# Splitting the last tile's final layernorm output between the Scalar and Vector engines, with the matching store wait and output order

A Trainium2 kernel in raw Bass, reviewed for correctness before it was run.

## The reference

~~~python
import numpy as np
import jax
import jax.numpy as jnp
def _softmax(x, axis=-1):
    return jax.nn.softmax(x, axis=axis)
def _gelu(x):
    return jax.nn.gelu(x, approximate=True)
def _silu(x):
    return jax.nn.silu(x)
def _sigmoid(x):
    return jax.nn.sigmoid(x)
def _layernorm(x, axis=-1, eps=1e-05):
    m = jnp.mean(x, axis=axis, keepdims=True)
    v = jnp.var(x, axis=axis, keepdims=True)
    return (x - m) / jnp.sqrt(v + eps)
def _scatter_add(tgt, idx, src, axis=0):
    return tgt.at[idx].add(src)
def _segment_sum(src, seg, n):
    return jax.ops.segment_sum(src, seg, n)
kernel_name = 'mk_seq_postln_d1_jaxref_r4_28171b'
def setup_inputs(seed: int=0):
    np.random.seed(seed)
    _w = jnp.asarray
    def _L0_attn_setup():
        import jax, jax.numpy as jnp
        import numpy as np
        ETA = 0.01
        ALPHA = 0.95
        THRESHOLD = 1.0
        B, S, IN, OUT = (4, 512, 512, 512)
        def _reference_tuple_inner(x, W, target_W, delta_W):
            y = jnp.einsum('bsi,oi->bso', x, W + delta_W)
            predicted = jnp.einsum('bsi,oi->bso', x, target_W)
            teach = y - predicted
            surprise = jnp.mean(jnp.linalg.norm(teach, axis=-1))
            denom = jnp.float32(B * S)
            delta = jnp.einsum('bso,bsi->oi', teach, x) / denom
            new_delta_W = jnp.where(surprise > THRESHOLD, ALPHA * delta_W + ETA * delta, delta_W)
            return (y, new_delta_W)
        key = jax.random.key(seed)
        k1, k2, k3, k4 = jax.random.split(key, 4)
        bound = 1.0 / np.sqrt(IN)
        x = jax.random.normal(k1, (B, S, IN), dtype=jnp.float32)
        W = jax.random.uniform(k2, (OUT, IN), jnp.float32, -bound, bound)
        target_W = jax.random.uniform(k3, (OUT, IN), jnp.float32, -bound, bound)
        delta_W = 0.01 * jax.random.normal(k4, (OUT, IN), dtype=jnp.float32)
        return {'x': x, 'W': W, 'target_W': target_W, 'delta_W': delta_W}
    _L0_attn_in = _L0_attn_setup()
    def _L0_ffn_setup():
        import jax, jax.numpy as jnp
        import numpy as np
        TARGET_SPARSITY = 0.9
        LN_EPS = 1e-05
        def ternary_quant(W):
            scale = jnp.mean(jnp.abs(W))
            q = jnp.clip(jnp.round(W / (scale + 1e-08)), -1.0, 1.0) * scale
            return W + jax.lax.stop_gradient(q - W)
        def layernorm(x, gamma, beta):
            mu = jnp.mean(x, axis=-1, keepdims=True)
            var = jnp.var(x, axis=-1, keepdims=True)
            return (x - mu) * jax.lax.rsqrt(var + LN_EPS) * gamma + beta
        key = jax.random.key(seed)
        ks = jax.random.split(key, 3)
        B, S, D, N = (4, 512, 512, 2048)
        x = jax.random.normal(ks[0], (B, S, D), dtype=jnp.float32)
        W_syn = jax.random.normal(ks[1], (N, D), dtype=jnp.float32) * (1.0 / np.sqrt(D))
        b_syn = jnp.zeros((N,), dtype=jnp.float32)
        W_out = jax.random.normal(ks[2], (D, N), dtype=jnp.float32) * (1.0 / np.sqrt(N))
        b_out = jnp.zeros((D,), dtype=jnp.float32)
        gamma = jnp.ones((D,), dtype=jnp.float32)
        beta = jnp.zeros((D,), dtype=jnp.float32)
        return {'x': x, 'W_syn': W_syn, 'b_syn': b_syn, 'W_out': W_out, 'b_out': b_out, 'gamma': gamma, 'beta': beta}
    _L0_ffn_in = _L0_ffn_setup()
    _d = {'L0_attn_x': _L0_attn_in['x'], 'L0_attn_W': _L0_attn_in['W'], 'L0_attn_target_W': _L0_attn_in['target_W'], 'L0_attn_delta_W': _L0_attn_in['delta_W'], 'L0_ffn_W_syn': _L0_ffn_in['W_syn'], 'L0_ffn_b_syn': _L0_ffn_in['b_syn'], 'L0_ffn_W_out': _L0_ffn_in['W_out'], 'L0_ffn_b_out': _L0_ffn_in['b_out'], 'L0_ffn_gamma': _L0_ffn_in['gamma'], 'L0_ffn_beta': _L0_ffn_in['beta']}
    _x0 = _d['L0_attn_x']
    _d['L0_attn_x'] = jax.random.normal(jax.random.fold_in(jax.random.key(seed), 1), (8, 512, 512), dtype=_x0.dtype)
    del _x0
    return _d
def reference(L0_attn_x, L0_attn_W, L0_attn_target_W, L0_attn_delta_W, L0_ffn_W_syn, L0_ffn_b_syn, L0_ffn_W_out, L0_ffn_b_out, L0_ffn_gamma, L0_ffn_beta):
    def _L0_attn_ref(x, W, target_W, delta_W):
        import jax, jax.numpy as jnp
        import numpy as np
        ETA = 0.01
        ALPHA = 0.95
        THRESHOLD = 1.0
        B, S, IN, OUT = (4, 512, 512, 512)
        def _reference_tuple_inner(x, W, target_W, delta_W):
            y = jnp.einsum('bsi,oi->bso', x, W + delta_W)
            predicted = jnp.einsum('bsi,oi->bso', x, target_W)
            teach = y - predicted
            surprise = jnp.mean(jnp.linalg.norm(teach, axis=-1))
            denom = jnp.float32(B * S)
            delta = jnp.einsum('bso,bsi->oi', teach, x) / denom
            new_delta_W = jnp.where(surprise > THRESHOLD, ALPHA * delta_W + ETA * delta, delta_W)
            return (y, new_delta_W)
        return _reference_tuple_inner(x, W, target_W, delta_W)[0]
    def _L0_ffn_ref(x, W_syn, b_syn, W_out, b_out, gamma, beta):
        import jax, jax.numpy as jnp
        import numpy as np
        TARGET_SPARSITY = 0.9
        LN_EPS = 1e-05
        def ternary_quant(W):
            scale = jnp.mean(jnp.abs(W))
            q = jnp.clip(jnp.round(W / (scale + 1e-08)), -1.0, 1.0) * scale
            return W + jax.lax.stop_gradient(q - W)
        def layernorm(x, gamma, beta):
            mu = jnp.mean(x, axis=-1, keepdims=True)
            var = jnp.var(x, axis=-1, keepdims=True)
            return (x - mu) * jax.lax.rsqrt(var + LN_EPS) * gamma + beta
        B, S, D = x.shape
        N = W_syn.shape[0]
        x_flat = x.reshape(-1, D)
        z = x_flat @ ternary_quant(W_syn).T + b_syn
        k = max(1, int(N * (1.0 - TARGET_SPARSITY)))
        topv, _ = jax.lax.top_k(z, k)
        thresh = topv[:, -1:]
        hidden = jnp.where(z >= thresh, jax.nn.relu(z), 0.0)
        out = hidden @ ternary_quant(W_out).T + b_out
        out = out.reshape(B, S, D)
        return layernorm(x + out, gamma, beta)
    x = L0_attn_x
    x = _layernorm(x + _L0_attn_ref(x, L0_attn_W, L0_attn_target_W, L0_attn_delta_W), axis=-1)
    x = _layernorm(x + _L0_ffn_ref(x, L0_ffn_W_syn, L0_ffn_b_syn, L0_ffn_W_out, L0_ffn_b_out, L0_ffn_gamma, L0_ffn_beta), axis=-1)
    return x
_drawn_inputs = setup_inputs
def setup_inputs(seed=0):
    import zlib
    import numpy as np
    out = dict(_drawn_inputs(seed))
    spreads = {'L0_ffn_b_syn': (0.0, 0.1),
     'L0_ffn_b_out': (0.0, 0.1),
     'L0_ffn_gamma': (1.0, 0.2),
     'L0_ffn_beta': (0.0, 0.1)}
    factors = {}
    for name, (base, spread) in spreads.items():
        noise = np.random.default_rng([zlib.crc32(name.encode()), seed]).standard_normal(out[name].shape)
        drawn = base * np.exp(spread * noise) if base else spread * noise
        out[name] = jnp.asarray(drawn.astype(out[name].dtype))
    for name, factor in factors.items():
        out[name] = (out[name] * factor).astype(out[name].dtype)
    return out
~~~

## The kernel before

This version passed the check below.

Parts that the change does not touch are left out, as marked.

~~~python
import concourse.bass as bass
from concourse import mybir
from contextlib import ExitStack
FP32 = mybir.dt.float32
FP16 = mybir.dt.float16
I32 = mybir.dt.int32
ALU = mybir.AluOpType
ACT = mybir.ActivationFunctionType
AX = mybir.AxisListType.X
P = 128
TOK, D, N = 4096, 512, 2048
TILES = TOK // P
PAIRS = TILES // 2
KD = D // P
KN = N // P
QB = 4
HALF = N // 2
NZ = 256
BANK = 512
TOPK = max(1, int(N * (1.0 - 0.9)))
LN_EPS = 1e-5
H_LIMIT = 16384.0
X_SCALE = 512.0
U_SCALE = X_SCALE * X_SCALE
VAR_EPS = LN_EPS * X_SCALE * X_SCALE
SS_SCALE = 1.0 / D ** 3
ROUNDS = 5
SPREAD = 1.2945
MIDDLE = TOPK - 4.5
SIGN_MID = 2 * MIDDLE - N
SLOPE = 0.9 / (2 * N * 0.1755)
DAMP = 0.4
GATE = 8.5
LOWEST = -3.0e38
EARLY, BETWEEN = 30, 8
LATE = {31: 8, 32: 18}
L_SEL, L_MM3, L_LN2, L_OUT = 2, 3, 4, 4
A_X, A_LN1, A_MM1 = 1, 3, 3
LAST = TILES - 1 + L_OUT
ZS, XS, OS = 6, 8, 3
TAIL = 4
def live(t):
    return 0 <= t < TILES
def upto(t):
    return min(max(t + 1, 0), TILES)
def postln_kernel(nc, x, xT, wT, dwT, w_synT, b_syn, w_outT, b_out, gamma, beta, out):
    ctx = ExitStack()
    with ctx:
        def sb(name, shape, dt=FP32):
            return ctx.enter_context(nc.sbuf_tensor(name, shape, dt))
        def pb(name, shape, dt=FP32):
            return ctx.enter_context(nc.psum_tensor(name, shape, dt))
        def sem(name):
            return ctx.enter_context(nc.semaphore(name))
        def wait(eng, s, value):
            if value > 0:
                eng.wait_ge(s, value)
        t_syn = sb("t_syn", [P, KD, N], FP16)
        t_out = sb("t_out", [P, KN, D], FP16)
        weff = sb("weff", [P, KD, D])
        bias_z = sb("bias_z", [P, N])
        vecs = sb("vecs", [P, 3, D])
        bout_s, gamma_s, beta_s = vecs[:, 0, :], vecs[:, 1, :], vecs[:, 2, :]
        ones = sb("ones", [P, P])
        place = sb("place", [P, 8])
# ... lines 66 to 77 left out
        junk_ln = sb("junk_ln", [P, 3, D], FP16)
        y_sb = sb("y_sb", [P, 2, D])
        sums = sb("sums", [P, 2, 2])
        nmean = sb("nmean", [P, 2, 2])
        ss = sb("ss", [P, 2, 3])
        var = sb("var", [P, 2, 3])
        rs = sb("rs", [P, 2, 3])
        b3 = sb("b3", [P, 2])
        t_col = sb("t_col", [P, 2, ROUNDS])
        base = sb("base", [P, 2])
# ... lines 88 to 109 left out
        u_ps = pb("u_ps", [P, BANK])
        o_ps = [pb(f"o_ps{k}", [P, BANK]) for k in range(OS)]
        neg_syn = hT[:, 0, 0, :, :].rearrange("p k t -> p (k t)")
        neg_out = hT[:, 1, 1, :, :].rearrange("p k t -> p (k t)")
# ... lines 114 to 117 left out
        dw_in = w_sb[:, :].rearrange("p (k n) -> p k n", k=KD)
        ident = y_sb[:, 0, 0:P]
        x_loaded = [sem(f"x_loaded{j}") for j in range(2)]
        weff_loaded = [sem(f"weff_loaded{h}") for h in range(2)]
# ... lines 122 to 180 left out
        v_made = sem("v_made")
        y_ready = sem("y_ready")
        def ln_no(s):
            return s + A_LN1 + 1
        def count_no(t, r):
# ... lines 186 to 191 left out
        def parts(t):
            return [slice(0, HALF), slice(HALF, N)] if t == TILES - 1 else [slice(0, N)]
        def chunks(cut):
            return slice(cut.start // P, cut.stop // P)
        def flag_at(t):
            if t < OS:
                return o_ps[t][0:1, 0:1]
            return z_ps[0:1, 1, 0:1]
        block = ctx.enter_context(nc.Block())
        @block.sync
        def _(sp):
# ... lines 203 to 206 left out
            def load(pair):
                j = pair % 2
                wait(sp, u_ready, 2 * pair - 2)
                sp.dma_start(xT_sb[:, j, :, :], xT_v[:, :, pair * 2 * P:(pair + 1) * 2 * P]).then_inc(x_loaded[j], 16)
            def load_out(k):
                dst = out_in[k].rearrange("p (c d) -> p c d", d=D)
                sp.dma_start(dst, outw_v[:, QB * k:QB * (k + 1), :]).then_inc(out_loaded[k], 16)
            wT_v, dwT_v = (a.rearrange("(k p) n -> p k n", p=P) for a in (wT, dwT))
            for h in range(2):
                sp.dma_start(weff[:, 2 * h:2 * h + 2, :], wT_v[:, 2 * h:2 * h + 2, :]).then_inc(weff_loaded[h], 16)
                sp.dma_start(dw_in[:, 2 * h:2 * h + 2, :], dwT_v[:, 2 * h:2 * h + 2, :]).then_inc(weff_loaded[h], 16)
            load(0)
            sp.dma_start(b_in[:, :], b_syn.rearrange("(p a) -> p a", p=P)).then_inc(b_loaded, 16)
            for k in range(KD):
                sp.dma_start(syn_in[k], syn_v[:, k, :]).then_inc(syn_loaded[k], 16)
            def transpose_x(t):
                j = t % 2
                sp.wait_ge(x_hi, t + 1)
                sp.wait_ge(x_lo, t + 1)
                wait(sp, z_ready, 2 * t - 2)
                sp.dma_start_transpose(out=xhT[:, j, :, :], in_=xh[:, j, :, :].rearrange("p h d -> p (h d)"))\
                    .then_inc(xT_done[j], 16)
            def transpose_hi(t):
                j = t % 2
                sp.wait_ge(h_checked, t + 1)
                for i, cut in enumerate(parts(t)):
                    sp.wait_ge(h_hi, t + 1 + i)
                    wait(sp, m3_done, t - 1)
                    sp.dma_start_transpose(out=hT[:, j, 0, chunks(cut), :], in_=hh[:, j, 0, cut]).then_inc(hiT[j][i], 16)
            def transpose_lo(t):
                j = t % 2
                for i, cut in enumerate(parts(t)):
                    sp.wait_ge(h_lo, t + 1 + i)
                    wait(sp, m3_done, t - 1)
                    sp.dma_start_transpose(out=hT[:, j, 1, chunks(cut), :], in_=hh[:, j, 1, cut]).then_inc(loT[j][i], 16)
            def store(t):
                j = t % 2
                sp.wait_ge(y_ready, t + 1)
                sp.dma_start(out_v[:, t:t + 1, :], y_sb[:, j:j + 1, :]).then_inc(stored[j], 16)
            transpose_x(0)
            sp.dma_start(bias_z[:, :], b_syn.rearrange("(a n) -> a n", a=1).broadcast_to([P, N]))\
                .then_inc(bsyn_loaded, 16)
            load(1)
            load_out(0)
            load_out(1)
            load_out(2)
            transpose_x(1)
            load_out(3)
            for k, src in enumerate((b_out, gamma, beta)):
                sp.dma_start(vecs[:, k, :], src.rearrange("(a n) -> a n", a=1).broadcast_to([P, D])).then_inc(vec_loaded, 16)
            load(2)
            for s in range(1, LAST + 2):
                if s % 2 and (s + 5) // 2 < PAIRS:
                    load((s + 5) // 2)
                if live(s + A_X):
                    transpose_x(s + A_X)
                if live(s - L_SEL):
                    transpose_hi(s - L_SEL)
                    transpose_lo(s - L_SEL)
                if live(s - 1 - L_OUT):
                    store(s - 1 - L_OUT)
            for j in range(2):
                sp.wait_ge(stored[j], 16 * (TILES // 2))
        @block.gpsimd
        def _(pool):
            g = nc.gpsimd
            made = 0
            for ap, value in ((ident, 0.0), (ones[:, :], 1.0), (cst[:, 0:3], -0.5), (cst[:, 3:4], 0.5),
                              (sums[:, :, :], 0.0), (ss[:, :, :], 0.0), (nmean[:, :, :], 0.0)):
                g.memset(ap, value).then_inc(pool_setup, 1)
                made += 1
# ... lines 278 to 287 left out
            def sigma():
                pool.wait_ge(sigma_var, 1)
                g.tensor_tensor(start[:, 0:1], sc[:, 14:15], cst[:, 3:4], ALU.pow).then_inc(sigma_step, 1)
                pool.wait_ge(sigma_step, 1)
                g.tensor_scalar(start[:, 1:2], start[:, 0:1], SPREAD, sc[:, 17:18], ALU.mult, ALU.add).then_inc(sigma_step, 1)
                g.tensor_scalar(start[:, 2:3], start[:, 0:1], -SLOPE, None, ALU.mult).then_inc(sigma_step, 1)
                pool.wait_ge(sigma_step, 3)
                g.tensor_scalar(start[:, 3:4], start[:, 2:3], SIGN_MID, start[:, 1:2], ALU.mult, ALU.add).then_inc(sigma_step, 1)
                g.tensor_scalar(start[:, 4:5], start[:, 2:3], SIGN_MID, None, ALU.mult).then_inc(sigma_step, 1)
                pool.wait_ge(sigma_step, 5)
            def mean_r(t):
                pool.wait_ge(r_made, t + 1)
                wait(pool, centred, t - 1)
                g.tensor_scalar(nmean[:, 0, t % 2:t % 2 + 1], sums[:, 0, t % 2:t % 2 + 1], -1.0 / D, None, ALU.mult)\
                    .then_inc(r_mean, 1)
            def mean_v(t):
                pool.wait_ge(v_made, t + 1)
                wait(pool, b3_ready, t - 1)
                g.tensor_scalar(nmean[:, 1, t % 2:t % 2 + 1], sums[:, 1, t % 2:t % 2 + 1], -1.0 / D, None, ALU.mult)\
                    .then_inc(v_mean, 1)
            def scales(s):
                j, a, l, e = s % 2, s + A_LN1, s - L_MM3, s - L_OUT
                wait(pool, sq_done[0], upto(a))
                wait(pool, sq_done[1], upto(l))
                wait(pool, sq_done[2], upto(e))
                g.tensor_scalar(var[:, j, :], ss[:, j, :], SS_SCALE, VAR_EPS, ALU.mult, ALU.add).then_inc(ln_var, 1)
                pool.wait_ge(ln_var, ln_no(s))
                g.tensor_tensor(rs[:, j, :], var[:, j, :], cst[:, 0:3], ALU.pow).then_inc(rs_ready, 1)
                if live(e):
                    pool.wait_ge(rs_ready, ln_no(s))
                    pool.wait_ge(v_mean, e + 1)
                    g.tensor_tensor(b3[:, j:j + 1], nmean[:, 1, e % 2:e % 2 + 1], rs[:, j, 2:3], ALU.mult).then_inc(b3_ready, 1)
            def add_bout(t):
                pool.wait_ge(x1_ready, t + 1)
                wait(pool, r_made, t - 1)
                g.tensor_tensor(x1b[:, t % 2, :], x1s[:, t % XS, :], bout_s, ALU.add).then_inc(x1b_made, 1)
            def add_beta(t):
                wait(pool, v_made, t - 1)
                g.tensor_tensor(x1g[:, t % 2, :], x1s[:, t % XS, :], beta_s, ALU.add).then_inc(x1g_made, 1)
            steps_made = [0]
            def step(ins):
# ... lines 329 to 331 left out
            def second_base(t):
                pool.wait_ge(t_first, t + 1)
                g.tensor_tensor(base[:, t % 2:t % 2 + 1], t_col[:, t % 2, 1:2], start[:, 4:5], ALU.add).then_inc(base_made, 1)
            def update(t, r):
                j = t % 2
# ... lines 337 to 363 left out
                g.tensor_scalar(t_col[:, j, r + 1:r + 2], move, slope[:, j, r:r + 1], t_col[:, j, r:r + 1],
                                ALU.mult, ALU.add).then_inc(updated[r - 2], 1)
                pool.wait_ge(updated[r - 2], t + 1)
            scales(-3)
# ... lines 368 to 391 left out
        def _(act):
            a_ = nc.scalar
            def sum_syn(k, i, n):
                act.wait_ge(syn_loaded[k], 16)
                wait(act, abs_summed, i - 1)
                a_.activation(junk[:, i % 2, 0:n], syn_in[k][:, 0:n], ACT.Abs, accum_out=psyn[:, k:k + 1]).then_inc(abs_summed, 1)
            def sign_syn(i):
                c, k = divmod(i, KD)
                act.wait_ge(scaled, 1)
                wait(act, t_syn_made, i - 3)
                a_.activation(side[i % 4], syn_in[k][:, c * HALF:(c + 1) * HALF], ACT.Sign, bias=sc[:, 2:3])\
                    .then_inc(over, 1)
            def sum_out(k):
                act.wait_ge(out_loaded[k], 16)
                act.wait_ge(nnz_summed, 1)
                act.wait_ge(abs_summed, 2 + k)
                a_.activation(junk[:, k % 2, :], out_in[k], ACT.Abs, accum_out=pout[:, k:k + 1]).then_inc(abs_summed, 1)
            def sum_nnz():
                act.wait_ge(t_syn_made, KD)
                act.wait_ge(abs_summed, 2)
                a_.activation(junk[:, 0, 0:KD * NZ].rearrange("p (k n) -> p k n", k=KD), t_syn[:, :, 0:NZ], ACT.Square,
                              accum_out=nsyn[:, :]).then_inc(nnz_summed, 1)
            def square1(s, t):
                act.wait_ge(u_ready, t + 1)
                wait(act, ln_var, ln_no(s - 2))
                wait(act, sq_done[0], t)
                a_.activation(junk_ln[:, 0, :], u_ps[:, :], ACT.Square, scale=D / X_SCALE,
                              accum_out=ss[:, s % 2, 0:1]).then_inc(sq_done[0], 1)
            def square2(s, t):
                act.wait_ge(r_made, t + 1)
                wait(act, ln_var, ln_no(s - 2))
                wait(act, sq_done[1], t)
                a_.activation(junk_ln[:, 1, :], o_ps[t % OS][:, :], ACT.Square, bias=sums[:, 0, t % 2:t % 2 + 1], scale=-float(D),
                              accum_out=ss[:, s % 2, 1:2]).then_inc(sq_done[1], 1)
            def square3(s, t):
                act.wait_ge(v_made, t + 1)
                wait(act, ln_var, ln_no(s - 2))
                wait(act, sq_done[2], t)
                a_.activation(junk_ln[:, 2, :], o_ps[t % OS][:, :], ACT.Square, bias=sums[:, 1, t % 2:t % 2 + 1], scale=-float(D),
                              accum_out=ss[:, s % 2, 2:3]).then_inc(sq_done[2], 1)
            def count(t, r):
                j = t % 2
                if r == 0:
# ... lines 435 to 438 left out
                    at = start[:, 1:2]
                else:
                    at = t_col[:, j, r:r + 1]
                    if r == 1:
                        act.wait_ge(t_first, t + 1)
                    elif r == 2:
                        act.wait_ge(t_second, t + 1)
                    else:
                        act.wait_ge(updated[r - 3], t + 1)
                    if r == ROUNDS - 1:
                        wait(act, selected, t - 1)
                n = count_no(t, r)
                wait(act, counted, n - 2)
                a_.activation(junk[:, n % 2, :], z_sb[:, t % ZS, :], ACT.Sign, bias=at, scale=-1.0,
                              accum_out=signs[:, j, r:r + 1]).then_inc(counted, 1)
            def first_step(t):
                act.wait_ge(counted, count_no(t, 0))
                a_.activation(t_col[:, t % 2, 1:2], signs[:, t % 2, 0:1], ACT.Identity,
                              bias=start[:, 3:4], scale=start[:, 2:3]).then_inc(t_first, 1)
            def second_step(t):
                act.wait_ge(counted, count_no(t, 1))
                act.wait_ge(base_made, t + 1)
                a_.activation(t_col[:, t % 2, 2:3], signs[:, t % 2, 1:2], ACT.Identity,
                              bias=base[:, t % 2:t % 2 + 1], scale=start[:, 2:3]).then_inc(t_second, 1)
            def ln1_out(s, t):
                act.wait_ge(rs_ready, ln_no(s))
                wait(act, x1g_made, t - XS + 1)
                a_.activation(x1s[:, t % XS, :], u_ps[:, :], ACT.Copy, scale=rs[:, s % 2, 0:1]).then_inc(x1_ready, 1)
            def hi_x(t):
                act.wait_ge(x1_ready, t + 1)
                wait(act, xT_done[t % 2], 16 * (t // 2))
                a_.activation(xh[:, t % 2, 0, :], x1s[:, t % XS, :], ACT.Copy).then_inc(x_hi, 1)
            def ln3_out(s, t):
                act.wait_ge(b3_ready, t + 1)
                wait(act, stored[t % 2], 16 * (t // 2))
                a_.activation(y_sb[:, t % 2, :], o_ps[t % OS][:, :], ACT.Identity, bias=b3[:, s % 2:s % 2 + 1],
                              scale=rs[:, s % 2, 2:3]).then_inc(y_ready, 1)
            def hi_h(t):
                wait(act, h_lo, t - 1)
                wait(act, hiT[t % 2][0], 16 * (t // 2))
                for i, cut in enumerate(parts(t)):
                    act.wait_ge(h_made, t + 1 + i)
                    a_.activation(hh[:, t % 2, 0, cut], w_sb[:, cut], ACT.Copy, scale=sc[:, 6:7]).then_inc(h_hi, 1)
            square1(-3, 0)
            ln1_out(-3, 0)
            hi_x(0)
            sum_syn(2, 0, N)
            sum_syn(3, 1, HALF)
            square1(-2, 1)
            sign_syn(0)
            sign_syn(1)
            sign_syn(2)
            ln1_out(-2, 1)
            hi_x(1)
            sign_syn(3)
            sign_syn(4)
            sum_nnz()
            for i in range(5, 8):
                sign_syn(i)
            sum_out(0)
            square1(-1, 2)
            sum_out(1)
            count(0, 0)
            first_step(0)
            ln1_out(-1, 2)
            hi_x(2)
            count(0, 1)
            second_step(0)
            square1(0, 3)
            count(0, 2)
            ln1_out(0, 3)
            count(0, 3)
            hi_x(3)
            for s in range(1, LAST + 1):
                l, e, a = s - L_MM3, s - L_OUT, s + A_LN1
                if live(s):
                    count(s, 0)
                if s == TILES:
                    count(s - 1, 4)
                if live(l):
                    square2(s, l)
                if live(a):
                    square1(s, a)
                if live(s):
                    first_step(s)
                if live(s - 1) and 1 < s < TILES:
                    count(s - 1, 4)
                if live(s):
                    count(s, 1)
                    second_step(s)
                if s == 1:
                    count(0, 4)
                if live(s):
                    count(s, 2)
                if live(a):
                    ln1_out(s, a)
                if s == TILES:
                    ln3_out(s, e)
                if live(s - 1):
                    hi_h(s - 1)
                if live(s):
                    count(s, 3)
                if live(a):
                    hi_x(a)
                if live(l):
                    square3(s + 1, l)
                if live(e) and s != TILES:
                    ln3_out(s, e)
        @block.vector
        def _(dve):
            v = nc.vector
            nstep = [0]
            def link(ins):
                nstep[0] += 1
                ins.then_inc(setup_step, 1)
                dve.wait_ge(setup_step, nstep[0])
            def syn_weights(i):
                c, k = divmod(i, KD)
                below_lo = neg_syn[:, (i % 2) * HALF:(i % 2 + 1) * HALF]
                wait(dve, t_syn_made, i - 1)
                link(v.tensor_scalar(below_lo, syn_in[k][:, c * HALF:(c + 1) * HALF], sc[:, 2:3], -1.0, ALU.is_lt, ALU.mult))
                dve.wait_ge(over, i + 1)
                v.tensor_tensor(t_syn[:, k, c * HALF:(c + 1) * HALF], side[i % 4], below_lo, ALU.max).then_inc(t_syn_made, 1)
            def first_weights(h):
                ks = range(2 * h, 2 * h + 2)
                dve.wait_ge(weff_loaded[h], 32)
                for k in ks:
                    v.scalar_tensor_tensor(weff[:, k, :], weff[:, k, :], 1.0, dw_in[:, k, :], ALU.mult, ALU.add,
                                           accum_out=wsum[:, k:k + 1]).then_inc(setup_step, 1)
                nstep[0] += 2
                dve.wait_ge(setup_step, nstep[0])
                dve.wait_ge(consts_made, 1)
                for k in ks:
                    at = weff[:, k, k * P:(k + 1) * P]
                    v.tensor_tensor(at, at, ident, ALU.add).then_inc(setup_step, 1)
                nstep[0] += 2
                link(v.tensor_scalar(wmean[:, 2 * h:2 * h + 2], wsum[:, 2 * h:2 * h + 2], 1.0, -U_SCALE / D, ALU.add, ALU.mult))
                for k in ks:
                    v.tensor_scalar(weff[:, k, :], weff[:, k, :], U_SCALE, wmean[:, k:k + 1], ALU.mult, ALU.add)\
                        .then_inc(weff_made, 1)
            def sum_syn(k, n0, i):
# ... lines 580 to 582 left out
            def first_sums():
                dve.wait_ge(b_loaded, 16)
                v.tensor_reduce(part[:, 1:2], b_in[:, :], AX, ALU.add).then_inc(setup_step, 1)
                nstep[0] += 1
                link(v.tensor_tensor(b_sq[:, :], b_in[:, :], b_in[:, :], ALU.mult))
                link(v.tensor_reduce(part[:, 2:3], b_sq[:, :], AX, ALU.add))
            def syn_scale():
                dve.wait_ge(abs_summed, 2)
                v.tensor_reduce(part[:, 0:1], psyn[:, :], AX, ALU.add).then_inc(part_summed, 1)
                dve.wait_ge(sums_ready, 1)
                link(v.tensor_scalar(sc[:, 0:1], o_ps[0][:, 0:1], 1.0 / (N * D), None, ALU.mult))
                link(v.tensor_scalar(sc[:, 1:2], sc[:, 0:1], 1e-8, 0.5, ALU.add, ALU.mult))
                v.tensor_scalar(sc[:, 2:3], sc[:, 1:2], -1.0, None, ALU.mult).then_inc(scaled, 1)
                dve.wait_ge(scaled, 1)
                v.tensor_copy(sc[:, 16:17], o_ps[0][:, 2:3]).then_inc(b_norm2, 1)
                link(v.tensor_scalar(sc[:, 17:18], o_ps[0][:, 1:2], 1.0 / N, None, ALU.mult))
            def scaling():
                dve.wait_ge(b_norm, 1)
                link(v.scalar_tensor_tensor(sc[:, 4:5], sc[:, 0:1], float(D), sc[:, 3:4], ALU.mult, ALU.add))
                link(v.tensor_scalar(sc[:, 4:5], sc[:, 4:5], 1e-20, None, ALU.max))
                link(v.tensor_scalar(sc[:, 5:6].bitcast(I32), sc[:, 4:5].bitcast(I32), 0x7F800000, None,
# ... lines 604 to 615 left out
            def spread_out():
                dve.wait_ge(sums_ready, 2)
                v.scalar_tensor_tensor(sc[:, 14:15], o_ps[1][:, 0:1], sc[:, 15:16], sc[:, 12:13], ALU.mult, ALU.add)\
                    .then_inc(sigma_var, 1)
            def sum_out(k):
# ... lines 621 to 623 left out
            def out_part():
                dve.wait_ge(abs_summed, 4)
                v.tensor_reduce(part_out[:, :], pout[:, :], AX, ALU.add).then_inc(part_summed, 1)
            def out_scale():
                dve.wait_ge(sums_ready, 3)
                link(v.tensor_scalar(sc[:, 8:9], o_ps[2][:, 0:1], 1.0 / (N * D), None, ALU.mult))
                link(v.tensor_scalar(sc[:, 9:10], sc[:, 8:9], 1e-8, 0.5, ALU.add, ALU.mult))
                link(v.tensor_scalar(sc[:, 10:11], sc[:, 9:10], -1.0, None, ALU.mult))
                link(v.tensor_scalar(sc[:, 11:12], sc[:, 5:6], sc[:, 8:9], X_SCALE / H_LIMIT, ALU.mult, ALU.mult))
# ... lines 633 to 640 left out
            def lo_h(t):
                j = t % 2
                wait(dve, loT[j][0], 16 * (t // 2))
                for i, cut in enumerate(parts(t)):
                    dve.wait_ge(h_hi, t + 1 + i)
                    v.scalar_tensor_tensor(hh[:, j, 1, cut], w_sb[:, cut], sc[:, 6:7], hh[:, j, 0, cut], ALU.mult,
                                           ALU.subtract).then_inc(h_lo, 1)
            def below(t):
# ... lines 649 to 657 left out
            def select(t):
# ... lines 659 to 661 left out
                dve.wait_ge(counted, count_no(t, 4))
                v.tensor_scalar(pick[:, j, :], place[:, :], said, None, ALU.is_equal, ALU.add,
                                accum_out=hit[:, j:j + 1]).then_inc(thr_made, 1)
                dve.wait_ge(thr_made, 2 * t + 1)
# ... lines 666 to 669 left out
            def evac(t, c):
# ... lines 671 to 677 left out
                v.scalar_tensor_tensor(z_sb[:, t % ZS, c * HALF:(c + 1) * HALF], z_ps[:, c, :], sc[:, 7:8],
                                       bias_z[:, c * HALF:(c + 1) * HALF], ALU.mult, ALU.add).then_inc(z_evac, 1)
            def lo_x(t):
                j = t % 2
# ... lines 682 to 684 left out
            def hidden(t):
                dve.wait_ge(thr_made, 2 * t + 2)
                for i, cut in enumerate(parts(t)):
                    z = z_sb[:, t % ZS, cut]
                    v.scalar_tensor_tensor(w_sb[:, cut], z, thr[:, t % 2:t % 2 + 1], z, ALU.is_ge, ALU.mult).then_inc(h_made, 1)
                    if i == 0:
                        general(t)
# ... lines 692 to 704 left out
                    with dve.Fori(0, full):
                        v.max(out=m8[:, j, :], in_=w_sb[:, :])
                        dve.drain()
                        v.match_replace(out=w_sb[:, :], in_to_replace=m8[:, j, :], in_values=w_sb[:, :],
                                        imm_value=LOWEST)
                        dve.drain()
                    v.max(out=m8[:, j, :], in_=w_sb[:, :])
                    dve.drain()
                    v.tensor_scalar(thr[:, j:j + 1], m8[:, j, last:last + 1], 0.0, None, ALU.max)
                    dve.drain()
                    v.scalar_tensor_tensor(w_sb[:, :], z, thr[:, j:j + 1], z, ALU.is_ge, ALU.mult)
                    dve.drain()
                    v.tensor_scalar(hh[:, j, 0, :], w_sb[:, :], sc[:, 6:7], None, ALU.mult)
                    dve.drain()
                dve.sem_inc(h_checked, 1)
            def centre(t):
                dve.wait_ge(r_mean, t + 1)
                dve.wait_ge(sq_done[1], t + 1)
                if t == 0:
                    dve.wait_ge(vecs_made, 1)
                v.scalar_tensor_tensor(o_ps[t % OS][:, :], o_ps[t % OS][:, :], nmean[:, 0, t % 2:t % 2 + 1], gamma_s,
                                       ALU.add, ALU.mult).then_inc(centred, 1)
            def add_v(s, t):
                dve.wait_ge(centred, t + 1)
                dve.wait_ge(rs_ready, ln_no(s - 1))
                dve.wait_ge(x1g_made, t + 1)
                wait(dve, v_mean, t - 1)
                wait(dve, sq_done[2], t - 1)
                v.scalar_tensor_tensor(o_ps[t % OS][:, :], o_ps[t % OS][:, :], rs[:, (s - 1) % 2, 1:2], x1g[:, t % 2, :],
                                       ALU.mult, ALU.add, accum_out=sums[:, 1, t % 2:t % 2 + 1]).then_inc(v_made, 1)
            def add_r(t):
                dve.wait_ge(m3_done, t + 1)
                dve.wait_ge(x1b_made, t + 1)
                wait(dve, r_mean, t - 1)
                wait(dve, sq_done[1], t - 1)
                v.scalar_tensor_tensor(o_ps[t % OS][:, :], o_ps[t % OS][:, :], sc[:, 11:12], x1b[:, t % 2, :],
                                       ALU.mult, ALU.add, accum_out=sums[:, 0, t % 2:t % 2 + 1]).then_inc(r_made, 1)
            first_weights(0)
            first_weights(1)
            first_sums()
            sum_syn(0, 0, 0)
            lo_x(0)
            sum_syn(1, 0, 1)
            sum_syn(3, HALF, KD)
            syn_scale()
            for i in range(3):
                syn_weights(i)
            spread()
            syn_weights(3)
            lo_x(1)
            for i in range(4, 7):
                syn_weights(i)
            spread_out()
            evac(0, 0)
            syn_weights(7)
            evac(0, 1)
            scaling()
            sum_out(2)
            evac(1, 0)
            sum_out(3)
            out_part()
# ... lines 766 to 770 left out
            top8(0)
            out_weights(1)
            select(0)
            lo_x(3)
            evac(2, 0)
            hidden(0)
            scale_vecs()
            evac(2, 1)
            out_weights(2)
            lo_h(0)
            out_weights(3)
            for s in range(3, LAST + 1):
                f, l, d, a = s - L_SEL, s - L_MM3, s - L_LN2, s + A_X
                if s == 3:
                    evac(s, 0)
                if live(f):
                    below(f)
                    top8(f)
                if live(a):
                    lo_x(a)
                if live(f):
                    select(f)
                if live(d) and f != TILES - 1:
                    centre(d)
                if live(f):
                    hidden(f)
                if f == TILES - 1:
                    centre(d)
                if live(d):
                    add_v(s, d)
                if live(s) and s > 3:
                    evac(s, 0)
                if live(f):
                    lo_h(f)
                if live(s):
                    evac(s, 1)
                if live(l):
                    add_r(l)
        @block.tensor
        def _(pe):
            mm = nc.tensor.matmul
            def mm1(t):
                j = (t // 2) % 2
                pe.wait_ge(x_loaded[j], 16 * (t // 4 + 1))
                wait(pe, x1_ready, t)
                for k in range(KD):
                    if t == 0:
                        pe.wait_ge(weff_made, k + 1)
                    last = mm(u_ps[:, :], xT_sb[:, j, k, (t % 2) * P:(t % 2 + 1) * P], weff[:, k, :],
                              start=k == 0, stop=k == KD - 1)
                last.then_inc(u_ready, 1)
            def mm2(t, c):
                j = t % 2
                if c == 0:
                    pe.wait_ge(xT_done[j], 16 * (t // 2 + 1))
                if c == 1 and OS <= t - L_SEL:
                    pe.wait_ge(flag_read, t - L_SEL + 1)
                wait(pe, z_evac, 2 * t + c - 1)
                for k in range(KD):
                    if t == 0:
                        pe.wait_ge(t_syn_made, c * KD + k + 1)
                    for h in range(2):
                        for b in range(HALF // BANK):
                            n0 = c * HALF + b * BANK
                            last = mm(z_ps[:, c, b * BANK:(b + 1) * BANK], xhT[:, j, h * KD + k, :],
                                      t_syn[:, k, n0:n0 + BANK], start=k == 0 and h == 0,
                                      stop=k == KD - 1 and h == 1)
                last.then_inc(z_ready, 1)
            def mm3_hi(t):
                j = t % 2
                wait(pe, y_ready, t - OS + 1)
                if t < OS:
                    pe.wait_ge(flag_read, t + 1)
                for i, cut in enumerate(parts(t)):
                    pe.wait_ge(hiT[j][i], 16 if i else 16 * (t // 2 + 1))
                    for c in range(cut.start // P, cut.stop // P):
                        mm(o_ps[t % OS][:, :], hT[:, j, 0, c, :], t_out[:, c, :], start=c == 0, stop=False)
            def mm3_lo(t):
                j = t % 2
                for i, cut in enumerate(parts(t)):
                    pe.wait_ge(loT[j][i], 16 if i else 16 * (t // 2 + 1))
                    for c in range(cut.start // P, cut.stop // P):
                        last = mm(o_ps[t % OS][:, :], hT[:, j, 1, c, :], t_out[:, c, :], start=False, stop=c == KN - 1)
                last.then_inc(m3_done, 1)
            def flags(t):
                pe.wait_ge(selected, t + 1)
                wait(pe, flag_read, t)
                if t >= OS:
                    pe.wait_ge(z_evac, 2 * upto(t + 1))
                mm(flag_at(t), ones[:, 0:1], ok[:, t % 2:t % 2 + 1], start=True, stop=True).then_inc(flag_ready, 1)
# ... lines 861 to 871 left out
            keep_busy(BETWEEN)
            total(o_ps[0][:, 0:3], part[:, :], part_summed, 1)
            keep_busy(BETWEEN)
            mm2(0, 0)
            total(o_ps[1][:, 0:1], nsyn[:, :], nnz_summed, 1)
            mm1(2)
            mm2(0, 1)
            mm2(1, 0)
            mm1(3)
            mm2(1, 1)
            total(o_ps[2][:, 0:1], part_out[:, :], part_summed, 2)
            mm1(4)
            for s in range(2, LAST + 1):
                f, l = s - L_SEL, s - L_MM3
                if live(s):
                    mm2(s, 0)
                if live(s) and not OS <= f:
                    mm2(s, 1)
                if live(l):
# ... lines 891 to 901 left out
                if s in LATE:
                    pe.wait_ge(x1_ready, TILES)
                    keep_busy(LATE[s], u_ps[:, 0:P])
_INS = ["x", "xT", "wT", "dwT", "w_synT", "b_syn", "w_outT", "b_out", "gamma", "beta"]
def kernel(L0_attn_x, L0_attn_W, L0_attn_target_W, L0_attn_delta_W, L0_ffn_W_syn, L0_ffn_b_syn, L0_ffn_W_out,
# ... lines 907 to 919 left out
    for name in _INS:
        a = np.ascontiguousarray(host[name])
        arrays[f"in_{name}"] = a
        args.append(nc.dram_tensor(f"in_{name}", a.shape, mybir.dt.from_np(a.dtype), kind="ExternalInput").ap())
    args.append(nc.dram_tensor("out_y", (TOK, D), FP32, kind="ExternalOutput").ap())
# ... lines 925 to 928 left out
~~~

## The change

The change shortens the kernel's tail. For the last of the 32 tiles the Scalar engine writes only columns 0 to 191 of `y_sb`, while the Vector engine, idle by then, writes columns 192 to 511 as `(v + nmean) * rs` straight from PSUM. Both halves increment `y_ready`, so the last store waits for one more count. The special early placement of `ln3_out` at `s == TILES` is dropped, so every step uses the same order.

~~~diff
--- before.py
+++ after.py
@@ -31,8 +31,9 @@
 SLOPE = 0.9 / (2 * N * 0.1755)
 DAMP = 0.4
 GATE = 8.5
 LOWEST = -3.0e38
+LAST_CUT = 192
 EARLY, BETWEEN = 30, 8
 LATE = {31: 8, 32: 18}
 L_SEL, L_MM3, L_LN2, L_OUT = 2, 3, 4, 4
 A_X, A_LN1, A_MM1 = 1, 3, 3
@@ -240,9 +241,9 @@
                     wait(sp, m3_done, t - 1)
                     sp.dma_start_transpose(out=hT[:, j, 1, chunks(cut), :], in_=hh[:, j, 1, cut]).then_inc(loT[j][i], 16)
             def store(t):
                 j = t % 2
-                sp.wait_ge(y_ready, t + 1)
+                sp.wait_ge(y_ready, t + 1 + (t == TILES - 1))
                 sp.dma_start(out_v[:, t:t + 1, :], y_sb[:, j:j + 1, :]).then_inc(stored[j], 16)
             transpose_x(0)
             sp.dma_start(bias_z[:, :], b_syn.rearrange("(a n) -> a n", a=1).broadcast_to([P, N]))\
                 .then_inc(bsyn_loaded, 16)
@@ -468,11 +469,12 @@
                 act.wait_ge(x1_ready, t + 1)
                 wait(act, xT_done[t % 2], 16 * (t // 2))
                 a_.activation(xh[:, t % 2, 0, :], x1s[:, t % XS, :], ACT.Copy).then_inc(x_hi, 1)
             def ln3_out(s, t):
+                cut = slice(0, LAST_CUT if t == TILES - 1 else D)
                 act.wait_ge(b3_ready, t + 1)
                 wait(act, stored[t % 2], 16 * (t // 2))
-                a_.activation(y_sb[:, t % 2, :], o_ps[t % OS][:, :], ACT.Identity, bias=b3[:, s % 2:s % 2 + 1],
+                a_.activation(y_sb[:, t % 2, cut], o_ps[t % OS][:, cut], ACT.Identity, bias=b3[:, s % 2:s % 2 + 1],
                               scale=rs[:, s % 2, 2:3]).then_inc(y_ready, 1)
             def hi_h(t):
                 wait(act, h_lo, t - 1)
                 wait(act, hiT[t % 2][0], 16 * (t // 2))
@@ -531,19 +533,17 @@
                 if live(s):
                     count(s, 2)
                 if live(a):
                     ln1_out(s, a)
-                if s == TILES:
-                    ln3_out(s, e)
                 if live(s - 1):
                     hi_h(s - 1)
                 if live(s):
                     count(s, 3)
                 if live(a):
                     hi_x(a)
                 if live(l):
                     square3(s + 1, l)
-                if live(e) and s != TILES:
+                if live(e):
                     ln3_out(s, e)
         @block.vector
         def _(dve):
             v = nc.vector
@@ -731,8 +731,15 @@
                 wait(dve, v_mean, t - 1)
                 wait(dve, sq_done[2], t - 1)
                 v.scalar_tensor_tensor(o_ps[t % OS][:, :], o_ps[t % OS][:, :], rs[:, (s - 1) % 2, 1:2], x1g[:, t % 2, :],
                                        ALU.mult, ALU.add, accum_out=sums[:, 1, t % 2:t % 2 + 1]).then_inc(v_made, 1)
+            def last_out(s, t):
+                cut = slice(LAST_CUT, D)
+                dve.wait_ge(rs_ready, ln_no(s))
+                dve.wait_ge(v_mean, t + 1)
+                dve.wait_ge(stored[t % 2], 16 * (t // 2))
+                v.tensor_scalar(y_sb[:, t % 2, cut], o_ps[t % OS][:, cut], nmean[:, 1, t % 2:t % 2 + 1],
+                                rs[:, s % 2, 2:3], ALU.add, ALU.mult).then_inc(y_ready, 1)
             def add_r(t):
                 dve.wait_ge(m3_done, t + 1)
                 dve.wait_ge(x1b_made, t + 1)
                 wait(dve, r_mean, t - 1)
@@ -797,8 +804,10 @@
                 if f == TILES - 1:
                     centre(d)
                 if live(d):
                     add_v(s, d)
+                if d == TILES - 1:
+                    last_out(s, d)
                 if live(s) and s > 3:
                     evac(s, 0)
                 if live(f):
                     lo_h(f)
~~~

## The check

The check is the build for the chip, then a run in the instruction-level simulator with its race detector on. The run must end, and the outputs must be finite and agree with the reference within bounds. The ways it can end:

A. it passes
B. a data race: two accesses to the same memory (SBUF, PSUM or DRAM) that nothing orders, a PSUM bank conflict among them
C. a semaphore race: a wait that different increments can meet, or an increment or clear that is not ordered with a wait and can change what the wait sees
D. deadlock or hang: instructions wait on each other for ever, whether the build finds the cycle, the simulator stops, or the run times out
E. NaN or inf turns up in an output or on the way
F. wrong values: finite, but they differ from the reference by more than the check allows
G. a read of memory that was never written or still holds another tile's data, or an access out of bounds
H. the build refuses the kernel: no space, an operand or instruction that the hardware rules do not allow, or a check of the builder such as low-precision accumulation
I. the chip stops the program with an error

## The review, before the run

**`y_ready` (least trusted).** Before the change only ACT incremented it, so the value `t + 1` meant that tiles 0..t were written. Now DVE also increments it, in `last_out(35, 31)`. The last store waits for 33 = 32 ACT + 1 DVE, which needs every increment and is sound.

The store of tile 30 still waits for 31. That count can be 31 ACT increments, or 30 ACT increments plus the DVE one. It is safe only if `last_out` is ordered after ACT's `ln3_out(34, 30)`. Its waits are:
- `dve.wait_ge(rs_ready, ln_no(s))` is 39. It comes from `scales(35)`, which needs `sq_done[2]` at 32, that is `square3(35, 31)`. In ACT's step s=34 the code runs `square3(s + 1, l)` first and `ln3_out(s, e)` for tile 30 after it, so this orders nothing after tile 30's output.
- `v_mean` at 32 follows `add_v(35, 31)`. That needs `rs_ready` 38, hence `square2(34, 31)`, which is earlier still in ACT's order.
- `stored[1]` at 16 * 15 = 240 means that tile 29's store has landed. It says nothing of tile 30.

So ACT's tile 30 increment and DVE's tile 31 increment are unordered. If DVE came first, SP would store `y_sb[:, 0, :]` while ACT writes it. In likely timing ACT wins: it starts a 512-column op at once, while DVE waits for two Pool ops and then runs 320 columns. The values would then be right, but no semaphore guarantees it. A detector that works from ordering should report the wait for 31.

**PSUM bank of `o_ps[1]`.** Tile 31 uses `o_ps[31 % 3]`, one full 2 KiB bank. `last_out` reads columns 192..511 after `rs_ready` 39. ACT's `ln3_out(35, 31)` reads columns 0..191 after `b3_ready` 32, one Pool op later. Neither waits for the other, so they probably overlap. The Trainium skill's "PSUM — Partial Sum Buffer" page counts two engines reading one bank and quadrant together as a collision, even at disjoint columns. This is a second real fault. It is less certain that the detector reports a read against a read.

**`y_sb` slot 1.** The two writers use disjoint columns. Both wait for `stored[1]` at 240, so the read by tile 29's store is over. Safe.

**`o_ps[1]` data.** DVE's read follows its own `add_v` through `v_made`, Pool's `mean_v` and `v_mean`. `square3(35, 31)` is finished before `rs_ready` 39. Safe.

**`nmean` and `rs`.** Slots `nmean[:, 1, 1]` and `rs[:, 1, 2]` have no later writer in the code shown. Both are fp32 `[P, 1]` scalars, so the operands are legal.

**Removed early `ln3_out(32, 28)`.**
- It now follows `hi_h(31)` and `square3(33, 29)`. The latter needs `add_v(33, 29)`, which on DVE comes after `hidden(31)` and before `lo_h(31)`.
- `mm3_hi(31)` wants `y_ready` 29 only at PE step 34, and `mm3_hi(30)` wants 28, given at ACT step 31. There is no cycle.
- `scales(34)`, which rewrites `rs` slot 0, needs `square3(34, 30)`, later on ACT. Safe.

**PE's waits on `y_ready`.** They reach at most 29, and `last_out` depends on `m3_done` 32, so the DVE increment cannot meet them early.

**Trips and numerics.** `d == TILES - 1` holds once, at s=35, inside `range(3, LAST + 1)`. `(v + nmean) * rs` equals `v * rs + b3`. All 512 columns are written before the store.

Between the two faults, the wait for 31 is the plainer breach of ordering. The bank overlap could be reported first if reads against reads count.

Chances: A 15%, B 32%, C 47%, D 2%, E 0.5%, F 1.5%, G 0.5%, H 0.5%, I 1%.

Forecast: C.

## The result

The version failed with a semaphore race.

~~~text
SemaphoreRace: DVE (I-6448) increments semaphore 179:y_ready from 31 to 32 and is not ordered after SP (I-512)'s wait for it >= 31, which can be met by Activation (I-3780) (incremented it to 31) and also by this update: on hardware the wait may pass after either.
~~~

## The repair

A later version passed the same check. Against the failing version:

~~~diff
--- before.py
+++ after.py
@@ -26,19 +26,18 @@
 SS_SCALE = 1.0 / D ** 3
 ROUNDS = 5
 SPREAD = 1.2945
 MIDDLE = TOPK - 4.5
 SIGN_MID = 2 * MIDDLE - N
 SLOPE = 0.9 / (2 * N * 0.1755)
 DAMP = 0.4
 GATE = 8.5
 LOWEST = -3.0e38
-LAST_CUT = 192
 EARLY, BETWEEN = 30, 8
 LATE = {31: 8, 32: 18}
 L_SEL, L_MM3, L_LN2, L_OUT = 2, 3, 4, 4
 A_X, A_LN1, A_MM1 = 1, 3, 3
 LAST = TILES - 1 + L_OUT
 ZS, XS, OS = 6, 8, 3
 TAIL = 4
 def live(t):
     return 0 <= t < TILES
@@ -175,18 +174,19 @@
         hiT = [[sem(f"hiT{j}{i}") for i in range(j + 1)] for j in range(2)]
         loT = [[sem(f"loT{j}{i}") for i in range(j + 1)] for j in range(2)]
         x1b_made = sem("x1b_made")
         x1g_made = sem("x1g_made")
         m3_done = sem("m3_done")
         r_made = sem("r_made")
         centred = sem("centred")
         v_made = sem("v_made")
         y_ready = sem("y_ready")
+        y_last = sem("y_last")
         def ln_no(s):
             return s + A_LN1 + 1
         def count_no(t, r):
             s = t + (r == ROUNDS - 1)
             whole = 4 * upto(s - 1) + upto(s - 2)
             order = [0] * live(s) + [4] * live(s - 1) + [1, 2, 3] * live(s)
             if s == 1:
                 order = [0, 1, 4, 2, 3]
             return whole + order.index(r) + 1
@@ -236,19 +236,22 @@
                     sp.dma_start_transpose(out=hT[:, j, 0, chunks(cut), :], in_=hh[:, j, 0, cut]).then_inc(hiT[j][i], 16)
             def transpose_lo(t):
                 j = t % 2
                 for i, cut in enumerate(parts(t)):
                     sp.wait_ge(h_lo, t + 1 + i)
                     wait(sp, m3_done, t - 1)
                     sp.dma_start_transpose(out=hT[:, j, 1, chunks(cut), :], in_=hh[:, j, 1, cut]).then_inc(loT[j][i], 16)
             def store(t):
                 j = t % 2
-                sp.wait_ge(y_ready, t + 1 + (t == TILES - 1))
+                if t == TILES - 1:
+                    sp.wait_ge(y_last, 1)
+                else:
+                    sp.wait_ge(y_ready, t + 1)
                 sp.dma_start(out_v[:, t:t + 1, :], y_sb[:, j:j + 1, :]).then_inc(stored[j], 16)
             transpose_x(0)
             sp.dma_start(bias_z[:, :], b_syn.rearrange("(a n) -> a n", a=1).broadcast_to([P, N]))\
                 .then_inc(bsyn_loaded, 16)
             load(1)
             load_out(0)
             load_out(1)
             load_out(2)
             transpose_x(1)
@@ -464,22 +467,21 @@
             def ln1_out(s, t):
                 act.wait_ge(rs_ready, ln_no(s))
                 wait(act, x1g_made, t - XS + 1)
                 a_.activation(x1s[:, t % XS, :], u_ps[:, :], ACT.Copy, scale=rs[:, s % 2, 0:1]).then_inc(x1_ready, 1)
             def hi_x(t):
                 act.wait_ge(x1_ready, t + 1)
                 wait(act, xT_done[t % 2], 16 * (t // 2))
                 a_.activation(xh[:, t % 2, 0, :], x1s[:, t % XS, :], ACT.Copy).then_inc(x_hi, 1)
             def ln3_out(s, t):
-                cut = slice(0, LAST_CUT if t == TILES - 1 else D)
                 act.wait_ge(b3_ready, t + 1)
                 wait(act, stored[t % 2], 16 * (t // 2))
-                a_.activation(y_sb[:, t % 2, cut], o_ps[t % OS][:, cut], ACT.Identity, bias=b3[:, s % 2:s % 2 + 1],
+                a_.activation(y_sb[:, t % 2, :], o_ps[t % OS][:, :], ACT.Identity, bias=b3[:, s % 2:s % 2 + 1],
                               scale=rs[:, s % 2, 2:3]).then_inc(y_ready, 1)
             def hi_h(t):
                 wait(act, h_lo, t - 1)
                 wait(act, hiT[t % 2][0], 16 * (t // 2))
                 for i, cut in enumerate(parts(t)):
                     act.wait_ge(h_made, t + 1 + i)
                     a_.activation(hh[:, t % 2, 0, cut], w_sb[:, cut], ACT.Copy, scale=sc[:, 6:7]).then_inc(h_hi, 1)
             square1(-3, 0)
             ln1_out(-3, 0)
@@ -536,19 +538,19 @@
                     ln1_out(s, a)
                 if live(s - 1):
                     hi_h(s - 1)
                 if live(s):
                     count(s, 3)
                 if live(a):
                     hi_x(a)
                 if live(l):
                     square3(s + 1, l)
-                if live(e):
+                if live(e) and e < TILES - 1:
                     ln3_out(s, e)
         @block.vector
         def _(dve):
             v = nc.vector
             nstep = [0]
             def link(ins):
                 nstep[0] += 1
                 ins.then_inc(setup_step, 1)
                 dve.wait_ge(setup_step, nstep[0])
@@ -727,24 +729,23 @@
             def add_v(s, t):
                 dve.wait_ge(centred, t + 1)
                 dve.wait_ge(rs_ready, ln_no(s - 1))
                 dve.wait_ge(x1g_made, t + 1)
                 wait(dve, v_mean, t - 1)
                 wait(dve, sq_done[2], t - 1)
                 v.scalar_tensor_tensor(o_ps[t % OS][:, :], o_ps[t % OS][:, :], rs[:, (s - 1) % 2, 1:2], x1g[:, t % 2, :],
                                        ALU.mult, ALU.add, accum_out=sums[:, 1, t % 2:t % 2 + 1]).then_inc(v_made, 1)
             def last_out(s, t):
-                cut = slice(LAST_CUT, D)
                 dve.wait_ge(rs_ready, ln_no(s))
                 dve.wait_ge(v_mean, t + 1)
                 dve.wait_ge(stored[t % 2], 16 * (t // 2))
-                v.tensor_scalar(y_sb[:, t % 2, cut], o_ps[t % OS][:, cut], nmean[:, 1, t % 2:t % 2 + 1],
-                                rs[:, s % 2, 2:3], ALU.add, ALU.mult).then_inc(y_ready, 1)
+                v.tensor_scalar(y_sb[:, t % 2, :], o_ps[t % OS][:, :], nmean[:, 1, t % 2:t % 2 + 1],
+                                rs[:, s % 2, 2:3], ALU.add, ALU.mult).then_inc(y_last, 1)
             def add_r(t):
                 dve.wait_ge(m3_done, t + 1)
                 dve.wait_ge(x1b_made, t + 1)
                 wait(dve, r_mean, t - 1)
                 wait(dve, sq_done[1], t - 1)
                 v.scalar_tensor_tensor(o_ps[t % OS][:, :], o_ps[t % OS][:, :], sc[:, 11:12], x1b[:, t % 2, :],
                                        ALU.mult, ALU.add, accum_out=sums[:, 0, t % 2:t % 2 + 1]).then_inc(r_made, 1)
             first_weights(0)
             first_weights(1)
~~~

## Which parts matter

Each of these was run through the same check:

- only the part of the repair at lines 184 to 184 (from `def ln_no(s):`) of the failing version: failed with a semaphore race, as before
- only the part of the repair at lines 473 to 476 (from `cut = slice(0, LAST_CUT if t == TILES - 1 else D)`) of the failing version: failed with a semaphore race, as before
- only the part of the repair at lines 545 to 545 (from `if live(e):`) of the failing version: failed with a semaphore race, as before
- the repair without its part at lines 35 to 35 (from `LAST_CUT = 192`) of the failing version: passed the check
- the repair without its part at lines 245 to 245 (from `sp.wait_ge(y_ready, t + 1 + (t == TILES - 1))`) of the failing version: deadlocked ("DeadlockException: Deadlock detected! / simulate(): machine quiescent with 5 timeline(s) still parked — deadlock: /   core 0 I-514: parked on SemWait { wait: SyncWait { sync_type: semaphore, id: 179, ant_name: Some("y_ready"), wait_mode: sem_ge_imm, wait_value: Some(33), wait_reg: None }, receive_overhead_ns: 0 }")
- the repair without its part at lines 545 to 545 (from `if live(e):`) of the failing version: failed with a data race ("PsumBankConflict: PSUM bank conflict (core 0): Activation READ(o_ps1) and the earlier DVE READ(o_ps1) both use PSUM bank 6, partitions 0-31, and nothing orders them: the earlier instruction is DVE instruction #521 and engine Activation is only synchronized with DVE instructions through #520. Two engines may not access one 2048-byte PSUM bank within the same 32-partition quadrant at the same time, reads included and whether or not their bytes overlap (here partitions 0-127 on DVE and 0-127 on Activation): the bank is one single-ported RAM per partition an")

## Why

**The fault.** The change gave `y_ready` a second incrementing engine. Up to then only ACT's `ln3_out` raised it, so a wait for `t + 1` meant that tiles 0 to t were written. The new `last_out` ends in `.then_inc(y_ready, 1)` on DVE. `last_out` runs once: `d == TILES - 1` with `d = s - 4` gives s = 35, the last value of `range(3, LAST + 1)`.

Only the last store's wait was raised: `t + 1 + (t == TILES - 1)` is 33 for tile 31. The store of tile 30 still waits for 31. That value can come from 31 ACT increments, or from 30 ACT increments and the DVE one.

Nothing orders DVE's increment after that wait, or after ACT's output of tile 30:
- `rs_ready` at `ln_no(35)` = 39 comes from `scales(35)`. Its latest ACT input for tile 31 is `square3(35, 31)`. In ACT's step s = 34, `square3(s + 1, l)` stands before `ln3_out(s, e)` for tile 30.
- `v_mean` at 32 follows `add_v(35, 31)`, which needs nothing from tile 30's output.
- `stored[1]` at 16 * 15 = 240 covers odd tiles up to 29.

In the simulated run ACT came first: the tool says that Activation "incremented it to 31" and that DVE then went "from 31 to 32". The report is about the order that hardware could take instead.

**What the repair does.** Its core is the new `y_last`. `last_out` increments that, and `store` waits for `y_last` at 1 for tile 31 and for `y_ready` at `t + 1` otherwise. Each count again has one incrementing engine, so a wait for 31 can only mean that ACT has finished tiles 0 to 30. This cures the fault; it does not only silence the check.

**A second fault stood behind it.** With all of the repair except the line-545 part, the semaphore race was not reported. The check stopped on a `PsumBankConflict` instead, ACT's read of `o_ps1` against DVE's. `ln3_out(35, 31)` and `last_out(35, 31)` both read `o_ps[31 % 3]`, and neither waits for the other. In that run both read all columns, while in the failing version they read disjoint ones. The message says that overlap of bytes does not matter. The condition `e < TILES - 1` removes ACT's read, and `last_out` then has to cover all 512 columns.

**The other parts:**
- The line-184 part alone only declares `y_last`; the race stayed.
- The parts at 473 to 476 and at 545, each alone, left the race as it was. By count, 545 alone could reach only 31 + 1 = 32 of 33, but the race was reported first.
- Without the line-245 part the run deadlocked. ACT's last `ln3_out` is tile 30, which brings `y_ready` to 31. DVE's last instruction for the tile increments `y_last`. After store(30) in SP's order stands the wait for `y_ready` at 33, which no later increment can meet. The other parked timelines are not shown.
- Removing `LAST_CUT` has no effect: the repair without that part passed.
- The dropped early `ln3_out` at `s == TILES` stays dropped in the passing version, so it is not the cause.

**Not settled.** Keeping the split with a semaphore that orders the two reads was not run. Nor was the repair without the part at 473 to 476; with ACT's last call gone, its cut never applies.

## On a chip

Yes, if DVE's increment comes first: SP could then start the store of `y_sb[:, 0, :]` before ACT has finished tile 30, and old or mixed rows could go out without an error; this rests on the code, and in the simulated order ACT came first. The unordered ACT and DVE reads of `o_ps[1]` are harmful as well if they overlap: the Trainium skill's page "PSUM — Partial Sum Buffer" says that two engines reading one bank and quadrant at once raise a collision error and mostly return wrong data.

## The review in hindsight

The review chose C and named the cause that the tool reported. The deciding step was to test the untouched wait of tile 30 as well as the edited one: "That count can be 31 ACT increments, or 30 ACT increments plus the DVE one." It then followed each of `last_out`'s three waits to its source and saw that `square3(s + 1, l)` stands before `ln3_out(s, e)` in ACT's step 34.

It also found the second fault, the shared bank of `o_ps[1]`. It left open whether two reads would be reported; the run without the line-545 part shows that they are. It placed the wait for 31 ahead of the bank overlap as the plainer breach, and the check did report that one first.

## What to carry to other kernels

When a second engine begins to increment a semaphore that counts one engine's work, recheck every wait on it, not only the one whose number was edited. A wait for the new full total needs every increment, but a lower wait may be met by the newcomer if nothing orders its increment later; a separate semaphore for the new engine removed that here. When one tile's PSUM output is split between two engines by columns, order the two accesses or give the whole bank to one engine, since reads against reads in one bank and quadrant conflict too.
